# A change to a kernel

A Trainium2 kernel in Tile for eight cores. Each change is traced through the code before it is run; then its result is given, and at the end why.

## The inputs

From the reference program:

~~~python
kernel_name = 'mk_seq_preln_d1_jaxref_r8_99ad74'
_drawn_inputs = setup_float32
def setup_float32(seed: int=0):
    np.random.seed(seed)
    _w = jnp.asarray
    def _L0_attn_setup():
        import jax, jax.numpy as jnp
        import numpy as np
        import math
        HIDDEN = 512
        NUM_HEADS = 32
        HEAD_DIM = HIDDEN // NUM_HEADS
        SCALE = 1.0 / HEAD_DIM
        def _alibi_slopes(n_heads: int) -> np.ndarray:
            cp2 = 2 ** math.floor(math.log2(n_heads))
            base = 2 ** (-2 ** (-(math.log2(cp2) - 3)))
            slopes = base ** np.arange(1, cp2 + 1, dtype=np.float32)
            if cp2 != n_heads:
                extra_base = 2 ** (-2 ** (-(math.log2(2 * cp2) - 3)))
                n_rem = min(cp2, n_heads - cp2)
                extra = extra_base ** np.arange(1, 1 + 2 * n_rem, 2, dtype=np.float32)
                slopes = np.concatenate([slopes, extra])
            return slopes.astype(np.float32)
        key = jax.random.key(0)
        k1, k2, k3, k4, k5 = jax.random.split(key, 5)
        B, S = (2, 256)
        return {'hidden_states': jax.random.normal(k1, (B, S, HIDDEN), dtype=jnp.float32), 'w_attn': jax.random.normal(k2, (HIDDEN, 3 * HIDDEN), dtype=jnp.float32) * 0.02, 'b_attn': jnp.zeros((3 * HIDDEN,), dtype=jnp.float32), 'w_proj': jax.random.normal(k3, (HIDDEN, HIDDEN), dtype=jnp.float32) * 0.02, 'b_proj': jnp.zeros((HIDDEN,), dtype=jnp.float32)}
    _L0_attn_in = _L0_attn_setup()
    def _L0_ffn_setup():
        import jax, jax.numpy as jnp
        import numpy as np
        HIDDEN = 512
        INTER = 1376
        key = jax.random.key(0)
        k0, k1, k2, k3 = jax.random.split(key, 4)
        scale_h = 1.0 / np.sqrt(HIDDEN)
        scale_i = 1.0 / np.sqrt(INTER)
        return {'x': jax.random.normal(k0, (4, 32, HIDDEN), dtype=jnp.float32), 'w_gate': jax.random.normal(k1, (INTER, HIDDEN), dtype=jnp.float32) * scale_h, 'w_up': jax.random.normal(k2, (INTER, HIDDEN), dtype=jnp.float32) * scale_h, 'w_down': jax.random.normal(k3, (HIDDEN, INTER), dtype=jnp.float32) * scale_i}
    _L0_ffn_in = _L0_ffn_setup()
    _d = {'L0_attn_hidden_states': _L0_attn_in['hidden_states'], 'L0_attn_w_attn': _L0_attn_in['w_attn'], 'L0_attn_b_attn': _L0_attn_in['b_attn'], 'L0_attn_w_proj': _L0_attn_in['w_proj'], 'L0_attn_b_proj': _L0_attn_in['b_proj'], 'L0_ffn_w_gate': _L0_ffn_in['w_gate'], 'L0_ffn_w_up': _L0_ffn_in['w_up'], 'L0_ffn_w_down': _L0_ffn_in['w_down']}
    _x0 = _d['L0_attn_hidden_states']
    _d['L0_attn_hidden_states'] = jax.random.normal(jax.random.fold_in(jax.random.key(0), 1), (4, 512, 512), dtype=_x0.dtype)
    del _x0
    return _d
def setup_float32(seed=0):
    import zlib
    import numpy as np
    out = dict(_drawn_inputs(seed))
    spreads = {'L0_attn_b_attn': (0.0, 0.1), 'L0_attn_b_proj': (0.0, 0.1)}
    factors = {}
    for name, (base, spread) in spreads.items():
        noise = np.random.default_rng([zlib.crc32(name.encode()), seed]).standard_normal(out[name].shape)
        drawn = base * np.exp(spread * noise) if base else spread * noise
        out[name] = jnp.asarray(drawn.astype(out[name].dtype))
    for name, factor in factors.items():
        out[name] = (out[name] * factor).astype(out[name].dtype)
    return out
def setup_inputs():
    return {k: jnp.asarray(v).astype(jnp.bfloat16) for k, v in setup_float32(0).items()}
~~~

## The kernel

This version passes the check below. Parts that the changes do not touch are left out, as marked.

~~~python
import numpy as np
import ml_dtypes
import concourse.bass as bass
import concourse.tile as tile
from concourse import mybir
from concourse.kernels.custom_comms.operand import get_peer_info
from concourse.libnrt import PhysicalAddress, logical_to_physical_core_id
F32 = mybir.dt.float32
BF16 = mybir.dt.bfloat16
ACT = mybir.ActivationFunctionType
ALU = mybir.AluOpType
PSUM = bass.MemoryType.PSUM
ENG = mybir.EngineType
S, H, NH, HD, P = 512, 512, 32, 16, 128
NL = 16
NIT = 11
VC = 17
LIMIT = 15.0
WIDE = 12
EPS = 1e-5
GROUP = [list(range(8))]
UNITS = (
# ... lines 23 to 25 left out
def input_shard_spec():
    batch = ("core_a", "core_b")
    return {
        "L0_attn_hidden_states": (batch, None, None),
        "L0_ffn_w_gate": (None, batch),
        "L0_ffn_w_up": (None, batch),
        "L0_ffn_w_down": (batch, None),
    }
def _slopes():
    return ((2.0 ** (-0.25)) ** np.arange(1, NH + 1, dtype=np.float64)).reshape(2, 1, NL)
def _decay_table():
    sl = _slopes()
    p = np.arange(P).reshape(1, P, 1)
    lift = np.maximum(0.0, 127.0 * sl - 43.0)
    tab = np.zeros((2, P, 5, NL))
    tab[:, :, 0, :] = np.exp(sl * (p - 127) + lift)
    for d in range(1, 4):
        tab[:, :, d, :] = np.exp(-128.0 * d * sl)
    tab[:, :, 4, :] = sl
    return tab.astype(np.float32)
def _rel_table():
    q = np.arange(S).reshape(S, 1)
    k = np.arange(S).reshape(1, S)
    rel = np.where(k <= q, (k - q).astype(np.float64), -1e30)
    return rel.reshape(4, P, S).astype(np.float32)
# ... lines 51 to 58 left out
    rows = np.arange(P)
# ... lines 60 to 65 left out
def _head_blocks():
    m = np.zeros((P, 8), dtype=np.float32)
    for p in range(P):
        m[p, p // 16] = 1.0 / 16.0
    return m.astype(ml_dtypes.bfloat16)
def _head_masks():
    m = np.zeros((P, 2), dtype=np.float32)
    for p in range(P):
        m[p, (p // 16) % 2] = 1.0 / 16.0
    return m
def vidx(d, kt):
    return (0, 4, 7, 9)[d] + kt
def peer(arm, rank):
    dst = PhysicalAddress.from_phys(
        logical_to_physical_core_id(arm.logical - arm.logical % 8 + rank, 0), node_id=arm.pa.node_id
    )
    info = get_peer_info(arm.pa, dst)
    return {"pid": info.peer_pid, "routing_id": info.peer_routing_id, "dma_engine_mask": info.peer_dma_mask}
def lanes(arm, rank):
    return bin(peer(arm, rank)["dma_engine_mask"]).count("1")
def kernel(tc, ins, outs):
# ... lines 87 to 100 left out
    with (
        tc.tile_pool(name="const", bufs=1) as cp,
        tc.tile_pool(name="work", bufs=2) as wp,
        tc.tile_pool(name="prob", bufs=20) as pp,
        tc.tile_pool(name="psc", bufs=2, space=PSUM) as psc,
        tc.tile_pool(name="psa", bufs=2, space=PSUM) as psa,
        tc.tile_pool(name="psv", bufs=2, space=PSUM) as psv,
    ):
        xt = cp.tile([P, 4, H], BF16, name="xt")
        xv = x[0].rearrange("(t p) h -> t p h", p=P)
        for t in range(4):
            (nc.sync if t % 2 == 0 else nc.scalar).dma_start(out=xt[:, t, :], in_=xv[t])
        ident = cp.tile([P, P], BF16, name="ident")
        nc.scalar.dma_start(out=ident[:], in_=ident_d[:])
        mhalf = cp.tile([P, 2], F32, name="mhalf")
        nc.vector.memset(mhalf[:], -0.5)
        scr = cp.tile([P, 2], F32, name="scr")
        nc.scalar.activation(out=scr[:], in_=mhalf[:], func=ACT.Exp)
        par = nc.sync.snap(nc.sync.partition_id() % 2)
        wq = cp.tile([P, 4, 3, 2 * P], BF16, name="wq")
        wq_v = w_attn.rearrange("(k p) (j two c) -> two p k j c", p=P, j=3, two=2)
        wg_n = cp.tile([P, 6, P], BF16, name="wg_n")
        wu_n = cp.tile([P, 6, P], BF16, name="wu_n")
        wd_n = cp.tile([P, 768], BF16, name="wd_n")
        brow = cp.tile([1, 6, P], BF16, name="brow")
        wtab = cp.tile([P, 5, NL], F32, name="wtab")
# ... lines 127 to 136 left out
        hm = cp.tile([P, 2], F32, name="hm")
# ... lines 138 to 143 left out
        xres = cp.tile([P, 2, H], BF16, name="xres")
# ... lines 145 to 147 left out
        wpj = cp.tile([P, 4, H], BF16, name="wpj")
        nc.sync.dma_start(out=wpj[:], in_=w_proj.rearrange("(k p) h -> p k h", p=P))
        bpr = cp.tile([1, H], BF16, name="bpr")
        nc.sync.dma_start(out=bpr[:], in_=b_proj[:].unsqueeze(0))
        km = cp.tile([P, 2, 4, S], BF16, name="km")
        warm = cp.tile([P, 512], BF16, name="warm")
        nc.vector.memset(warm[:], 0.0)
        nc.gpsimd.memset(km[:, 1].bitcast(F32), 0.0)
        one = cp.tile([1, P], BF16, name="one")
        nc.vector.memset(one[:], 1.0)
        nc.vector.memset(km[:, 0].bitcast(F32), 0.0)
        vp = cp.tile([P, 10, NL, VC], BF16, name="vp")
        blk = cp.tile([P, 8], BF16, name="blk")
        nc.sync.dma_start(out=blk[:], in_=blk_d[:])
        wgt = cp.tile([P, 8, 768], BF16, name="wgt")
        wud = cp.tile([P, 8, 1536], BF16, name="wud")
        xatt = [cp.tile([P, 2, 2, P], BF16, name=f"xatt{c}") for c in range(2)]
        yall = [cp.tile([P, 8, H], BF16, name="yall0")] + [cp.tile([P, 8, H // 2], BF16, name=f"yall1{h}") for h in range(2)]
        att = [cp.tile([P, 2, 2, P], BF16, name=f"att{c}") for c in range(2)]
        for t in yall[1:]:
            nc.gpsimd.memset(t[:].bitcast(F32), 0.0)
        def stoke(n):
            wu = psa.tile([P, 512], F32, name="wu", tag="acc")
            for _ in range(n):
                nc.tensor.matmul(wu[:], lhsT=warm[:, 0:P], rhs=warm[:], start=True, stop=True)
        stoke(11)
        xnT = cp.tile([P, 4, S], BF16, name="xnT")
        xst = cp.tile([P, 3, 6], F32, name="xst")
        xmv = cp.tile([P, 4, 2], F32, name="xmv")
        xsl = cp.tile([P, 8], F32, name="xsl")
        xrs = [cp.tile([P, 2], F32, name=f"xrs{u}") for u in range(2)]
        def mv_x(tt):
            return xsl[:, 0:2] if tt == 1 else xmv[:, tt, :]
        def stats_x(tt):
            st = xst[:, tt, :] if tt < 3 else xsl[:, 0:6]
            nc.vector.bn_stats(out=st, in_=xt[:, tt, :])
            nc.vector.bn_aggr(out=mv_x(tt), in_=st)
            u, t = divmod(tt, 2)
            nc.vector.tensor_scalar_add(out=xrs[u][:, t : t + 1], in0=mv_x(tt)[:, 1:2], scalar1=EPS)
        def rstd_x(u):
            nc.gpsimd.tensor_tensor(out=xrs[u][:], in0=xrs[u][:], in1=mhalf[:], op=ALU.pow)
        xn_of = {}
        def norm_x(tt):
            u, t = divmod(tt, 2)
            xn = wp.tile([P, H], BF16, name="xn", tag="xn", bufs=4)
            nc.vector.tensor_scalar(
                out=xn[:], in0=xt[:, tt, :], scalar1=mv_x(tt)[:, 0:1], scalar2=xrs[u][:, t : t + 1], op0=ALU.subtract,
                op1=ALU.mult,
            )
            xn_of[tt] = xn
        def transpose_x(tt, pool, tag):
            xn = xn_of[tt]
            pt = pool.tile([P, 4, P], BF16, name="pt", tag=tag)
            for k in range(4):
                nc.tensor.transpose(pt[:, k, :], xn[:, k * P : (k + 1) * P], ident[:])
            (nc.vector.tensor_copy if tt == 0 else nc.scalar.copy)(out=xnT[:, :, tt * P : (tt + 1) * P], in_=pt[:])
        qm = cp.tile([P, 2, 2, S], BF16, name="qm")
        kT = cp.tile([P, 2, S], BF16, name="kT")
        peak = cp.tile([P, 2, 2, 2], F32, name="peak")
        def spread(i, put):
            for g in range(4):
                rows = slice(32 * g, 32 * g + 32)
                put(km[rows, i, g, :], rows, i)
        bcol = cp.tile([P, 8], F32, name="bcol")
        def bias_columns():
            pb = psa.tile([P, 6], F32, name="pbc", tag="acc")
            for n in range(6):
                nc.tensor.matmul(pb[:, n : n + 1], lhsT=brow[0:1, n, :], rhs=one[:, 0:1], start=True, stop=True)
            nc.scalar.copy(out=bcol[:, 0:6], in_=pb[:])
            nc.scalar.activation(out=bcol[:, 6:8], in_=pb[:, 0:2], func=ACT.Abs)
        def qk_proj(u, i):
            pq = psv.tile([P, 256], F32, name="pq", tag="pv")
            pk = psa.tile([P, 256], F32, name="pk", tag="acc")
            toks = slice(256 * u, 256 * u + 256)
            for j, dst in ((0, pq), (1, pk)):
                for k in range(4):
                    nc.tensor.matmul(
                        dst[:], lhsT=wq[:, k, j, i * P : (i + 1) * P], rhs=xnT[:, k, toks], start=k == 0, stop=k == 3
                    )
            (nc.vector.tensor_copy if (u, i) == (0, 1) else nc.scalar.copy)(out=kT[:, i, toks], in_=pk[:])
            nc.vector.scalar_tensor_tensor(
                out=qm[:, i, :, toks],
                in0=pq[:].unsqueeze(1).to_broadcast([P, 2, 256]),
                scalar=bcol[:, i : i + 1],
                in1=hm[:].unsqueeze(2).to_broadcast([P, 2, 256]),
                op0=ALU.add,
                op1=ALU.mult,
            )
            for j, src in ((0, pq), (1, pk)):
                nc.vector.tensor_reduce(
                    out=peak[:, u, j, i : i + 1], in_=src[:], axis=mybir.AxisListType.X, op=ALU.max,
                    apply_absolute_value=True,
                )
        def bound():
            top = cp.tile([P, 2], F32, name="top")
            prod = cp.tile([P, 2, 2], BF16, name="prod")
            okf = cp.tile([1, 33], F32, name="okf")
            oki = cp.tile([1, 1], mybir.dt.int32, name="oki")
            nc.vector.tensor_tensor(out=top[:], in0=peak[:, 0, 1, :], in1=peak[:, 1, 1, :], op=ALU.max)
            nc.vector.tensor_tensor(
                out=peak[:, :, 0, :], in0=peak[:, :, 0, :], in1=bcol[:, 6:8].unsqueeze(1).to_broadcast([P, 2, 2]),
                op=ALU.add,
            )
            nc.vector.tensor_tensor(
                out=prod[:], in0=peak[:, :, 0, :], in1=top[:].unsqueeze(1).to_broadcast([P, 2, 2]), op=ALU.mult
            )
            pb = psa.tile([1, 32], F32, name="pb", tag="acc")
            for n in range(4):
                nc.tensor.matmul(
                    pb[:, 8 * n : 8 * n + 8], lhsT=prod[:, n // 2, n % 2 : n % 2 + 1], rhs=blk[:], start=True, stop=True
                )
            nc.vector.tensor_scalar(
                out=okf[:, 0:32], in0=pb[:], scalar1=LIMIT, scalar2=1.0, op0=ALU.is_le, op1=ALU.min, accum_out=okf[:, 32:33]
            )
            nc.vector.tensor_copy(out=oki[:], in_=okf[:, 32:33])
            return oki
        def v_proj(kt, pool, tag):
            pv = pool.tile([P, 2 * P], F32, name="pvp", tag=tag)
            for k in range(4):
                nc.tensor.matmul(
                    pv[:], lhsT=xnT[:, k, kt * P : (kt + 1) * P], rhs=wq[:, k, 2, :], start=k == 0, stop=k == 3
                )
            return pv
        def v_store(kt, pv):
            nc.vector.tensor_tensor(
                out=vp[:, vidx(0, kt), :, 0:16],
                in0=pv[:].rearrange("p (h d) -> p h d", h=NL),
                in1=wtab[:, 0, :].unsqueeze(2).to_broadcast([P, NL, 16]),
                op=ALU.mult,
            )
        def v_scale(d, kt):
            nc.gpsimd.tensor_tensor(
                out=vp[:, vidx(d, kt), :, :],
                in0=vp[:, vidx(0, kt), :, :],
                in1=wtab[:, d, :].unsqueeze(2).to_broadcast([P, NL, VC]),
                op=ALU.mult,
            )
        mine = cp.tile([P, 768], BF16, name="mine")
        mined = cp.tile([P, 1536], BF16, name="mined")
        def weight_prep(j, pool, tag):
            src = (wg_n, wu_n, wd_n)[j]
            pt = pool.tile([P, 6, P], BF16, name="wt", tag=tag)
            for m in range(6):
                blk = src[:, m, :] if j < 2 else src[:, m * P : (m + 1) * P]
                nc.tensor.transpose(pt[:, m, :], blk, ident[:])
            return pt
        def weight_copy(j, pt):
            dst = mined[:, (j - 1) * 768 : j * 768] if j > 0 else mine[:]
            nc.vector.tensor_copy(out=dst, in_=pt[:].rearrange("p m q -> p (m q)"))
        def weight_send(cc, dst, src, sem, local):
            inc = cc.remote_dma_broadcast_einops(
                dst[:], src[:], remote_sem=sem, repeat="R p f -> S p R f", local_sem=local
            )
            cc.wait_inc(sem, inc, acquire=[dst[:]])
        def scores(c, kind, i, kt, gp, wide):
            sc = psc.tile([P, 2, 512], F32, name="sc", tag="sc")
            parts = [(i, 2 * c, 2, 0)] if kind == "full" else [(0, kt, 1, 0), (1, kt, 1, 256)]
            for ii, t, n, o in parts:
                for g in range(2):
                    rg = 2 * gp + g
                    cols = slice(kt * P, (kt + 1) * P)
                    rows = slice(0, P) if wide else slice(32 * rg, 32 * rg + 32)
                    nc.tensor.matmul(
                        sc[:, g, o : o + 256 * n],
                        lhsT=km[:, ii, rg, cols] if wide else kT[rows, ii, cols],
                        rhs=qm[rows, ii, :, t * P : (t + n) * P],
                        start=True,
                        stop=True,
                    )
            pt = pp.tile([P, 2, 2, 2, P], BF16, name="pt", tag="pt")
            nc.scalar.activation(out=pt[:].rearrange("p g t h q -> p (g t h q)"), in_=sc[:].rearrange("p g f -> p (g f)"), func=ACT.Exp)
            if kt >= 2 * c:
                dg = pt[:].rearrange("p g h t q -> p (g h) t q")[:, :, 0, :] if kind == "full" else pt[:].rearrange("p g i h q -> p (g i h) q")
                nc.gpsimd.affine_select(
                    out=dg, in_=dg, pattern=[[0, dg.shape[1]], [1, P]], compare_op=ALU.is_ge, fill=0.0, base=0,
                    channel_multiplier=-1,
                )
            return pt
        pvt = {}
        seen = {}
        def attend(c, kind, i, kt, gp, pt):
            total = (2 * c + 1) * 16 + 8
            parts = [(i, 2 * c, 0), (i, 2 * c + 1, 1)] if kind == "full" else [(0, kt, 0), (1, kt, 1)]
            for ii, t, s in parts:
                if (c, ii) not in pvt:
                    pvt[c, ii] = psv.tile([P, 2, 8, VC], F32, name="pv", tag="pv")
                    seen[c, ii] = 0
                for g in range(2):
                    for hh in range(2):
                        h = 2 * (2 * gp + g) + hh
                        n = seen[c, ii] = seen[c, ii] + 1
                        nc.tensor.matmul(
                            pvt[c, ii][:, t - 2 * c, h, :],
                            lhsT=pt[:, g, hh, s, :] if kind == "full" else pt[:, g, s, hh, :],
                            rhs=vp[:, vidx(t - kt, kt), 8 * ii + h, :],
                            start=n == 1,
                            stop=n == total,
                        )
                if seen[c, ii] == total:
                    normalize(c, ii, pvt[c, ii])
        def normalize(c, i, pv):
            rd = wp.tile([P, 2, 8], F32, name="rd", tag="rd")
            nc.vector.reciprocal(out=rd[:], in_=pv[:, :, :, 16])
            nc.vector.tensor_tensor(
                out=att[c][:, :, i, :].rearrange("p t (h d) -> p t h d", d=HD),
                in0=pv[:, :, :, 0:HD],
                in1=rd[:].unsqueeze(3).to_broadcast([P, 2, 8, HD]),
                op=ALU.mult,
            )
        def exchange(cc, c, parts, sem, local):
            n = 0
            for arm in tc.SwitchCoreId([ENG.Pool], n=128):
                r = arm.logical % 8
                pr = r % 2
                to = peer(arm, r ^ 1)
                n = 0
                for i in parts:
                    cc.remote_dma(xatt[c][:, pr, i, :], att[c][:, 1 - pr, i, :], remote_sem=sem, local_sem=local, **to)
                    n += lanes(arm, r ^ 1)
                for i in parts:
                    nc.gpsimd.tensor_copy(out=xatt[c][:, pr, i, :], in_=att[c][:, pr, i, :])
                cc.wait_inc(
                    local, n, acquire_for_writing=[att[c][:, 1 - pr, i, :] for i in parts], block_collective=True
                )
            cc.wait_inc(sem, n, acquire=[xatt[c][:, h, i, :] for h in range(2) for i in parts])
        sent = {}
        def send_out(cc, piece, y, sem, rows, cols, queues):
            sent[piece] = y
            dst = yall[piece]
            src_v = dst[:].rearrange("p (b two) h -> two p b h", two=2)
            dst_v = out[:, rows, cols].rearrange("b (two p) h -> two p b h", two=2)
            def store():
                for two in range(2):
                    queues[two].dma_start(out=dst_v[two], in_=src_v[two])
            for arm in tc.SwitchCoreId([ENG.Pool] + ([ENG.SP] if piece == 0 else []), n=128):
# ... lines 383 to 387 left out
                if r == 0:
                    tot = 0
                    for s in range(8):
# ... lines 391 to 393 left out
                        tot += bin(get_peer_info(pa, arm.pa).peer_dma_mask).count("1")
                    cc.wait_inc(sem, tot, acquire=[dst[:]])
                    if piece == 0:
                        store()
                if piece == 2:
                    for p in (1, 2):
                        cc.wait_inc(
                            cc.sems[12 + p], lanes(arm, 0), acquire_for_writing=[sent[p][:]], block_collective=True
                        )
            if piece > 0:
                store()
        def post(cc, c, pp_, pg_, width):
            pool, tag = pp_
            po = pool.tile([P, 512], F32, name="po", tag=tag)
# ... lines 408 to 410 left out
            attnT = wp.tile([P, 4, P], BF16, name="attnT", tag="attnT")
            for part in ((0, 1),) if c == 0 else ((0,), (1,)):
                n0, nn = 2 * part[0], 2 * len(part)
                pt = pool.tile([P, 4, P], BF16, name="ptp", tag=tag)
# ... lines 415 to 431 left out
            st = wp.tile([P, 6], F32, name="st", tag="stb")
            mv = wp.tile([P, 2], F32, name="mv", tag="mvb")
            rs = wp.tile([P, 1], F32, name="rs", tag="rsb")
            xn = wp.tile([P, H], BF16, name="xn2", tag="xn2")
            x1 = wp.tile([P, H], F32, name="x1", tag="x1")
# ... lines 437 to 444 left out
            pt = pool.tile([P, 4, P], BF16, name="pt2", tag=tag)
            x2T = wp.tile([P, 4, P], BF16, name="x2T", tag="x2T")
# ... lines 447 to 461 left out
            hT = wp.tile([P, NIT, P], BF16, name="hT", tag="hT")
            b0 = 0
            for nb in (2, 2, 2, 2, 2, 1) if c == 0 else (4, 4, 2, 1):
                if c == 1 and nb <= 2:
                    pg = psv.tile([P, 2, 2, P], F32, name="pgs", tag="pv")
                else:
                    pg = pool.tile([P, 2, width, P], F32, name="pg", tag=tag)
# ... lines 469 to 483 left out
                th = wp.tile([P, 4, P], F32, name="th", tag="th")
# ... lines 485 to 493 left out
            for hcol in range(ncol):
                js = 4 // ncol
                pd = psa.tile([P, js, P], F32, name="pd", tag="acc")
                for it in range(NIT):
                    half, m = (0, it) if it < 5 else (1, it - 5)
                    nc.tensor.matmul(
                        pd[:],
                        lhsT=hT[:, it, :],
                        rhs=wud[:].rearrange("p (j two) f -> p j two f", two=2)[
                            :, js * hcol : js * hcol + js, half, 768 + m * P : 768 + m * P + P
                        ],
# ... lines 505 to 509 left out
                y = wp.tile([P, w], BF16, name="y", tag=f"y{c}")
# ... lines 511 to 515 left out
                send_out(
                    cc, piece, y, cc.sems[5 + piece], slice(2 * c * P, (2 * c + 2) * P),
                    slice(hcol * w, hcol * w + w), [nc.sync, nc.scalar if piece == 2 else nc.sync],
                )
        def pump(gen, n):
            for _ in range(n):
                if next(gen, "end") == "end":
                    return
        todo = [(c, *un, gp) for c in range(2) for un in UNITS[c] for gp in range(2)]
        made = []
        done = [0]
        def produce(n):
            for _ in range(n):
                if len(made) < len(todo):
                    made.append(scores(*todo[len(made)], len(made) >= WIDE))
        def consume(n):
            for _ in range(n):
                attend(*todo[done[0]], made[done[0]])
                done[0] += 1
        pv23 = []
        def exact():
            vraw = cp.tile([P, 4, NL, HD], BF16, name="vraw")
            slow = cp.tile([P, 4, NL, VC], BF16, name="slow")
            rw = cp.tile([P, NL], F32, name="rw")
            rel = cp.tile([P, S], F32, name="rel")
            sb = cp.tile([P, S], F32, name="sb")
            pr = cp.tile([P, S], BF16, name="pr")
            prT = cp.tile([P, 4, P], BF16, name="prT")
            qs = cp.tile([P, P], BF16, name="qs")
            ks = cp.tile([P, S], BF16, name="ks")
            vs = cp.tile([P, 4, HD], BF16, name="vs")
            tiny = cp.tile([P, 4], F32, name="tiny")
            nc.vector.memset(slow[:], 1.0)
            for kt in (2, 3):
                nc.vector.tensor_copy(out=vraw[:, kt], in_=pv23[kt - 2][:].rearrange("p (h d) -> p h d", d=HD))
            for kt in range(2):
                nc.vector.reciprocal(out=rw[:], in_=vp[:, vidx(0, kt), :, 16])
                nc.vector.tensor_tensor(
                    out=vraw[:, kt], in0=vp[:, vidx(0, kt), :, 0:HD], in1=rw[:].unsqueeze(2).to_broadcast([P, NL, HD]),
                    op=ALU.mult,
                )
            for i in range(2):
                spread(i, lambda dst, rows, i: nc.vector.tensor_copy(out=dst, in_=kT[rows, i, :]))
            with tc.For_i(0, 4) as t:
                nc.sync.dma_start(out=rel[:], in_=rel_d[bass.ds(t, 1)].squeeze(0))
                with tc.For_i(0, 2) as i, tc.For_i(0, 4) as g, tc.For_i(0, 2) as hh:
                    one = [bass.ds(i, 1), bass.ds(g, 1), bass.ds(hh, 1)]
                    nc.vector.tensor_copy(
                        out=qs[:],
                        in_=qm[:].rearrange("p i h (t q) -> p i h t q", q=P)[:, one[0], one[2], bass.ds(t, 1), :]
                        .squeeze(3).squeeze(2).squeeze(1),
                    )
                    nc.vector.tensor_copy(out=ks[:], in_=km[:, one[0], one[1], :].squeeze(2).squeeze(1))
                    nc.vector.tensor_copy(
                        out=vs[:],
                        in_=vraw[:].rearrange("p k (i g h) d -> p i g h k d", i=2, h=2)[:, one[0], one[1], one[2]]
                        .squeeze(3).squeeze(2).squeeze(1),
                    )
# ... lines 574 to 578 left out
                    ps = psc.tile([P, S], F32, name="xs", tag="sc")
# ... lines 580 to 589 left out
                    px = psc.tile([P, 4, P], BF16, name="px", tag="sc")
                    for kt in range(4):
                        nc.tensor.transpose(px[:, kt, :], pr[:, kt * P : (kt + 1) * P], ident[:])
                    nc.vector.tensor_copy(out=prT[:], in_=px[:])
                    po = psc.tile([P, HD], F32, name="xo", tag="sc")
                    for kt in range(4):
                        nc.tensor.matmul(
                            po[:], lhsT=prT[:, kt, :], rhs=vs[:, kt, :], start=kt == 0, stop=kt == 3
                        )
                    nc.vector.reciprocal(out=tiny[:, 2:3], in_=tiny[:, 1:2])
                    nc.vector.tensor_scalar(
                        out=slow[:].rearrange("p t (i g h) d -> p t i g h d", i=2, h=2)[
                            :, bass.ds(t, 1), one[0], one[1], one[2], 0:HD
                        ].squeeze(4).squeeze(3).squeeze(2).squeeze(1),
                        in0=po[:], scalar1=tiny[:, 2:3], scalar2=None, op0=ALU.mult,
                    )
            nc.sync.dma_start(out=kT[:].rearrange("p i (t k) -> p i t k", t=4), in_=kcode_d[:])
            nc.sync.dma_start(out=qm[:].rearrange("p i h (t q) -> p i h t q", q=P), in_=qcode_d[:])
            nc.vector.memset(vp[:, 4:10], 0.0)
            nc.vector.memset(wtab[:, 1:4, :], 0.0)
            nc.vector.memset(wtab[:, 0, :], 1.0)
            for kt in (2, 3):
                nc.vector.tensor_copy(
                    out=pv23[kt - 2][:].rearrange("p (h d) -> p h d", d=HD), in_=slow[:, kt, :, 0:HD]
                )
            nc.vector.memset(mined[:], 0.0)
            nc.vector.tensor_copy(out=vp[:, 0:4], in_=slow[:])
            for t in range(2):
                for i in range(2):
                    nc.vector.tensor_copy(
                        out=att[0][:, t, i, :].rearrange("p (h d) -> p h d", d=HD), in_=slow[:, t, 8 * i : 8 * i + 8, 0:HD]
                    )
            for (c, kind, i, kt, gp), pt in list(zip(todo, made))[done[0] :]:
                nc.vector.memset(pt[:], 0.0)
                if kt >= 2 * c:
                    for s in range(1 if kind == "full" else 2):
                        for g in range(2):
                            nc.vector.tensor_copy(
                                out=pt[:, g, :, s, :] if kind == "full" else pt[:, g, s], in_=ident[:].unsqueeze(1).to_broadcast([P, 2, P])
                            )
        with tc.collective(
            replica_groups=GROUP,
            shared_outs=[wgt[:], wud[:], xatt[0][:], xatt[1][:]] + [t[:] for t in yall],
            sems=15,
        ) as cc:
            for tt in range(2):
                stats_x(tt)
            rstd_x(0)
            stats_x(2)
            for tt in range(2):
                norm_x(tt)
            stats_x(3)
            rstd_x(1)
            nc.gpsimd.tensor_copy(
                out=vp[:, 0:4, :, 16], in_=wtab[:, 0, :].unsqueeze(1).to_broadcast([P, 4, NL])
            )
            for t in range(2):
                transpose_x(t, psc, "sc")
                stoke(1)
            bias_columns()
            qk_proj(0, 0)
            produce(2)
            qk_proj(0, 1)
            produce(1)
            for t in range(2, 4):
                norm_x(t)
            weight_copy(0, weight_prep(0, psv, "pv"))
            weight_send(cc, wgt, mine, cc.sems[0], cc.sems[8])
            produce(1)
            v_store(0, v_proj(0, psa, "acc"))
            v_scale(1, 0)
            produce(1)
            v_store(1, v_proj(1, psa, "acc"))
            for t in range(2, 4):
                transpose_x(t, psa, "acc")
            produce(1)
            qk_proj(1, 0)
            produce(1)
            qk_proj(1, 1)
            produce(1)
            with tc.high_priority():
                oki = bound()
            consume(4)
            produce(1)
            consume(2)
            for d, kt in ((2, 0), (1, 1), (3, 0), (2, 1)):
                v_scale(d, kt)
            pv23.append(v_proj(2, psa, "acc"))
            produce(1)
            pv23.append(v_proj(3, psa, "acc"))
            wt = [weight_prep(j, psv, "pv") for j in (1, 2)]
            safe = nc.values_load(oki[0:1, 0:1], min_val=0, max_val=1)
            with tc.If(safe == 0):
                exact()
            exchange(cc, 0, [0, 1], cc.sems[2], cc.sems[10])
            first = post(cc, 0, (psa, "acc"), (psa, "acc"), 2)
            last = post(cc, 1, (psv, "pv"), (psc, "sc"), 4)
            produce(2)
            for j in (1, 2):
                weight_copy(j, wt[j - 1])
            weight_send(cc, wud, mined, cc.sems[1], cc.sems[9])
            v_store(2, pv23[0])
            v_store(3, pv23[1])
            v_scale(1, 2)
            for i in range(2):
                spread(i, lambda dst, rows, i: nc.vector.tensor_copy(out=dst, in_=kT[rows, i, :]))
            for n in (1, 1, 0, 1, 1, 1, 1, 1):
                consume(1)
                produce(1)
                pump(first, n)
            exchange(cc, 1, [0], cc.sems[3], cc.sems[11])
            for n in (2, 2, 2, 2, 1, 0):
                produce(1)
                consume(1)
                pump(first, n)
            with tc.high_priority():
                pump(last, 1)
            exchange(cc, 1, [1], cc.sems[4], cc.sems[12])
            for s, src in enumerate((mine, mined)):
                cc.wait_inc(
                    cc.sems[8 + s], nc.gpsimd.remote_dma_broadcast_local_sem_inc,
                    acquire_for_writing=[src[:]], block_collective=True,
                )
            nc.gpsimd.memset(wud[0:32].rearrange("p (j two) f -> p j two f", two=2)[:, :, 1, 768:896], 0.0)
            with tc.high_priority():
                pump(last, 1)
            pump(first, 3)
            with tc.high_priority():
                pump(last, 1)
            pump(first, 3)
            with tc.high_priority():
                pump(last, 1)
            pump(first, 1000)
            pump(last, 1000)
~~~

## The check

Each version is built for the chip and then run in the instruction-level simulator with its race detector on. The run must end, and the outputs must be finite and agree with the reference within bounds. A version can fail by a data race, a semaphore race, a deadlock, NaN or inf, wrong values, a read of memory that it has not written, or a refusal by the build. The simulator fills memory that was never written with NaN and refuses most reads of bytes that still belong to an earlier tile. Tile gives a tile its slot at its first write; tiles of one tag take their slots in the order in which the code first writes them, while other ready work may be reordered; a deadlock over slots is found when the kernel is built. The race detector takes semaphore waits and drains, with what follows from them, as order. Queue order serves between TensorE's matmuls and transposes, except in the row-tile case below; on another engine it does not order a compute instruction's write after an earlier compute instruction's read, whatever the distance. It also counts as data races, when nothing orders them, two engines on one PSUM bank and 32-partition quadrant, reads included; two matmuls from different row tiles of one tiling mode into one bank and quadrant; and two Pool instructions in which different Q7 cores both read or both write the same 16 partitions, the cores being counted from each operand's start partition. A wait on an engine's compute instruction covers its earlier compute instructions. Most reads of SBUF or PSUM bytes last written under another tensor's name are refused, padding included.

## Change 1, to the kernel above

~~~diff
--- before.py
+++ after.py
@@ -170,20 +170,15 @@
             wu = psa.tile([P, 512], F32, name="wu", tag="acc")
             for _ in range(n):
                 nc.tensor.matmul(wu[:], lhsT=warm[:, 0:P], rhs=warm[:], start=True, stop=True)
-        stoke(11)
         xnT = cp.tile([P, 4, S], BF16, name="xnT")
-        xst = cp.tile([P, 3, 6], F32, name="xst")
+        xst = cp.tile([P, 4, 6], F32, name="xst")
         xmv = cp.tile([P, 4, 2], F32, name="xmv")
-        xsl = cp.tile([P, 8], F32, name="xsl")
         xrs = [cp.tile([P, 2], F32, name=f"xrs{u}") for u in range(2)]
-        def mv_x(tt):
-            return xsl[:, 0:2] if tt == 1 else xmv[:, tt, :]
         def stats_x(tt):
-            st = xst[:, tt, :] if tt < 3 else xsl[:, 0:6]
-            nc.vector.bn_stats(out=st, in_=xt[:, tt, :])
-            nc.vector.bn_aggr(out=mv_x(tt), in_=st)
+            nc.vector.bn_stats(out=xst[:, tt, :], in_=xt[:, tt, :])
+            nc.vector.bn_aggr(out=xmv[:, tt, :], in_=xst[:, tt, :])
             u, t = divmod(tt, 2)
-            nc.vector.tensor_scalar_add(out=xrs[u][:, t : t + 1], in0=mv_x(tt)[:, 1:2], scalar1=EPS)
+            nc.vector.tensor_scalar_add(out=xrs[u][:, t : t + 1], in0=xmv[:, tt, 1:2], scalar1=EPS)
         def rstd_x(u):
             nc.gpsimd.tensor_tensor(out=xrs[u][:], in0=xrs[u][:], in1=mhalf[:], op=ALU.pow)
         xn_of = {}
@@ -191,16 +186,21 @@
             u, t = divmod(tt, 2)
             xn = wp.tile([P, H], BF16, name="xn", tag="xn", bufs=4)
             nc.vector.tensor_scalar(
-                out=xn[:], in0=xt[:, tt, :], scalar1=mv_x(tt)[:, 0:1], scalar2=xrs[u][:, t : t + 1], op0=ALU.subtract,
+                out=xn[:], in0=xt[:, tt, :], scalar1=xmv[:, tt, 0:1], scalar2=xrs[u][:, t : t + 1], op0=ALU.subtract,
                 op1=ALU.mult,
             )
             xn_of[tt] = xn
-        def transpose_x(tt, pool, tag):
-            xn = xn_of[tt]
-            pt = pool.tile([P, 4, P], BF16, name="pt", tag=tag)
-            for k in range(4):
-                nc.tensor.transpose(pt[:, k, :], xn[:, k * P : (k + 1) * P], ident[:])
-            (nc.vector.tensor_copy if tt == 0 else nc.scalar.copy)(out=xnT[:, :, tt * P : (tt + 1) * P], in_=pt[:])
+        def transpose_x(tts, pool, tag):
+            pt = pool.tile([P, len(tts), 4, P], BF16, name="pt", tag=tag)
+            for n, tt in enumerate(tts):
+                for k in range(4):
+                    nc.tensor.transpose(pt[:, n, k, :], xn_of[tt][:, k * P : (k + 1) * P], ident[:])
+            return pt
+        def transpose_copy(tts, pt, put):
+            put(
+                out=xnT[:, :, tts[0] * P : (tts[-1] + 1) * P].rearrange("p k (t q) -> p t k q", q=P),
+                in_=pt[:],
+            )
         qm = cp.tile([P, 2, 2, S], BF16, name="qm")
         kT = cp.tile([P, 2, S], BF16, name="kT")
         peak = cp.tile([P, 2, 2, 2], F32, name="peak")
@@ -215,29 +215,35 @@
                 nc.tensor.matmul(pb[:, n : n + 1], lhsT=brow[0:1, n, :], rhs=one[:, 0:1], start=True, stop=True)
             nc.scalar.copy(out=bcol[:, 0:6], in_=pb[:])
             nc.scalar.activation(out=bcol[:, 6:8], in_=pb[:, 0:2], func=ACT.Abs)
-        def qk_proj(u, i):
-            pq = psv.tile([P, 256], F32, name="pq", tag="pv")
-            pk = psa.tile([P, 256], F32, name="pk", tag="acc")
+        acc = {}
+        def proj(j, u, i):
+            dst = acc[j, u, i] = (psv, psa)[j].tile([P, 256], F32, name="pqk", tag=("pv", "acc")[j])
             toks = slice(256 * u, 256 * u + 256)
-            for j, dst in ((0, pq), (1, pk)):
-                for k in range(4):
-                    nc.tensor.matmul(
-                        dst[:], lhsT=wq[:, k, j, i * P : (i + 1) * P], rhs=xnT[:, k, toks], start=k == 0, stop=k == 3
-                    )
-            (nc.vector.tensor_copy if (u, i) == (0, 1) else nc.scalar.copy)(out=kT[:, i, toks], in_=pk[:])
+            for k in range(4):
+                nc.tensor.matmul(
+                    dst[:], lhsT=wq[:, k, j, i * P : (i + 1) * P], rhs=xnT[:, k, toks], start=k == 0, stop=k == 3
+                )
+        def k_store(u, i):
+            nc.scalar.copy(out=kT[:, i, 256 * u : 256 * u + 256], in_=acc[1, u, i][:])
+        def q_store(u, i):
+            pq = acc[0, u, i]
             nc.vector.scalar_tensor_tensor(
-                out=qm[:, i, :, toks],
+                out=qm[:, i, :, 256 * u : 256 * u + 256],
                 in0=pq[:].unsqueeze(1).to_broadcast([P, 2, 256]),
                 scalar=bcol[:, i : i + 1],
                 in1=hm[:].unsqueeze(2).to_broadcast([P, 2, 256]),
                 op0=ALU.add,
                 op1=ALU.mult,
             )
-            for j, src in ((0, pq), (1, pk)):
-                nc.vector.tensor_reduce(
-                    out=peak[:, u, j, i : i + 1], in_=src[:], axis=mybir.AxisListType.X, op=ALU.max,
-                    apply_absolute_value=True,
-                )
+            nc.vector.tensor_reduce(
+                out=peak[:, u, 0, i : i + 1], in_=pq[:], axis=mybir.AxisListType.X, op=ALU.max,
+                apply_absolute_value=True,
+            )
+        def k_peak(u):
+            nc.vector.tensor_reduce(
+                out=peak[:, u, 1, :], in_=kT[:, :, 256 * u : 256 * u + 256], axis=mybir.AxisListType.X, op=ALU.max,
+                apply_absolute_value=True,
+            )
         def bound():
             top = cp.tile([P, 2], F32, name="top")
             prod = cp.tile([P, 2, 2], BF16, name="prod")
@@ -314,6 +320,8 @@
                         start=True,
                         stop=True,
                     )
+            return sc
+        def prob(c, kind, i, kt, gp, sc):
             pt = pp.tile([P, 2, 2, 2, P], BF16, name="pt", tag="pt")
             nc.scalar.activation(out=pt[:].rearrange("p g t h q -> p (g t h q)"), in_=sc[:].rearrange("p g f -> p (g f)"), func=ACT.Exp)
             if kt >= 2 * c:
@@ -522,17 +530,18 @@
                 if next(gen, "end") == "end":
                     return
         todo = [(c, *un, gp) for c in range(2) for un in UNITS[c] for gp in range(2)]
-        made = []
+        made, raw = [], []
         done = [0]
-        def produce(n):
+        def sc(n=1):
             for _ in range(n):
-                if len(made) < len(todo):
-                    made.append(scores(*todo[len(made)], len(made) >= WIDE))
-        def consume(n):
+                raw.append(scores(*todo[len(raw)], len(raw) >= WIDE))
+        def ex(n=1):
+            for _ in range(n):
+                made.append(prob(*todo[len(made)], raw[len(made)]))
+        def at(n=1):
             for _ in range(n):
                 attend(*todo[done[0]], made[done[0]])
                 done[0] += 1
-        pv23 = []
         def exact():
             vraw = cp.tile([P, 4, NL, HD], BF16, name="vraw")
             slow = cp.tile([P, 4, NL, VC], BF16, name="slow")
@@ -547,7 +556,12 @@
             tiny = cp.tile([P, 4], F32, name="tiny")
             nc.vector.memset(slow[:], 1.0)
             for kt in (2, 3):
-                nc.vector.tensor_copy(out=vraw[:, kt], in_=pv23[kt - 2][:].rearrange("p (h d) -> p h d", d=HD))
+                pv = psc.tile([P, 2 * P], F32, name="xv", tag="sc")
+                for k in range(4):
+                    nc.tensor.matmul(
+                        pv[:], lhsT=xnT[:, k, kt * P : (kt + 1) * P], rhs=wq[:, k, 2, :], start=k == 0, stop=k == 3
+                    )
+                nc.vector.tensor_copy(out=vraw[:, kt], in_=pv[:].rearrange("p (h d) -> p h d", d=HD))
             for kt in range(2):
                 nc.vector.reciprocal(out=rw[:], in_=vp[:, vidx(0, kt), :, 16])
                 nc.vector.tensor_tensor(
@@ -608,11 +622,12 @@
             nc.vector.memset(vp[:, 4:10], 0.0)
             nc.vector.memset(wtab[:, 1:4, :], 0.0)
             nc.vector.memset(wtab[:, 0, :], 1.0)
+            nc.vector.memset(xnT[:, :, 256:512], 0.0)
             for kt in (2, 3):
+                nc.vector.tensor_copy(out=xnT[:, kt - 2, kt * P : (kt + 1) * P], in_=ident[:])
                 nc.vector.tensor_copy(
-                    out=pv23[kt - 2][:].rearrange("p (h d) -> p h d", d=HD), in_=slow[:, kt, :, 0:HD]
-                )
-            nc.vector.memset(mined[:], 0.0)
+                    out=wq[:, kt - 2, 2, :].rearrange("p (h d) -> p h d", d=HD), in_=slow[:, kt, :, 0:HD]
+                )
             nc.vector.tensor_copy(out=vp[:, 0:4], in_=slow[:])
             for t in range(2):
                 for i in range(2):
@@ -632,92 +647,132 @@
             shared_outs=[wgt[:], wud[:], xatt[0][:], xatt[1][:]] + [t[:] for t in yall],
             sems=15,
         ) as cc:
-            for tt in range(2):
-                stats_x(tt)
-            rstd_x(0)
-            stats_x(2)
-            for tt in range(2):
-                norm_x(tt)
-            stats_x(3)
-            rstd_x(1)
-            nc.gpsimd.tensor_copy(
-                out=vp[:, 0:4, :, 16], in_=wtab[:, 0, :].unsqueeze(1).to_broadcast([P, 4, NL])
-            )
-            for t in range(2):
-                transpose_x(t, psc, "sc")
-                stoke(1)
-            bias_columns()
-            qk_proj(0, 0)
-            produce(2)
-            qk_proj(0, 1)
-            produce(1)
-            for t in range(2, 4):
-                norm_x(t)
-            weight_copy(0, weight_prep(0, psv, "pv"))
-            weight_send(cc, wgt, mine, cc.sems[0], cc.sems[8])
-            produce(1)
-            v_store(0, v_proj(0, psa, "acc"))
-            v_scale(1, 0)
-            produce(1)
-            v_store(1, v_proj(1, psa, "acc"))
-            for t in range(2, 4):
-                transpose_x(t, psa, "acc")
-            produce(1)
-            qk_proj(1, 0)
-            produce(1)
-            qk_proj(1, 1)
-            produce(1)
-            with tc.high_priority():
+            with tc.manual_schedule(engines={ENG.PE, ENG.Activation, ENG.DVE, ENG.Pool}):
+                vcopy, scopy = nc.vector.tensor_copy, nc.scalar.copy
+                for tt in range(2):
+                    stats_x(tt)
+                rstd_x(0)
+                stats_x(2)
+                for tt in range(2):
+                    norm_x(tt)
+                stoke(11)
+                p0 = transpose_x([0], psc, "sc")
+                p1 = transpose_x([1], psc, "sc")
+                transpose_copy([0], p0, vcopy)
+                transpose_copy([1], p1, scopy)
+                stats_x(3)
+                rstd_x(1)
+                nc.gpsimd.tensor_copy(
+                    out=vp[:, 0:4, :, 16], in_=wtab[:, 0, :].unsqueeze(1).to_broadcast([P, 4, NL])
+                )
+                bias_columns()
+                proj(1, 0, 0)
+                proj(0, 0, 0)
+                k_store(0, 0)
+                q_store(0, 0)
+                proj(1, 0, 1)
+                proj(0, 0, 1)
+                sc(2)
+                k_store(0, 1)
+                ex(2)
+                for tt in range(2, 4):
+                    norm_x(tt)
+                q_store(0, 1)
+                wt = weight_prep(0, psa, "acc")
+                p2 = transpose_x([2, 3], psa, "acc")
+                transpose_copy([2, 3], p2, vcopy)
+                sc()
+                weight_copy(0, wt)
+                weight_send(cc, wgt, mine, cc.sems[0], cc.sems[8])
+                k_peak(0)
+                ex()
+                proj(1, 1, 0)
+                sc()
+                ex()
+                proj(0, 1, 0)
+                k_store(1, 0)
+                q_store(1, 0)
+                sc()
+                ex()
+                pv = v_proj(0, psa, "acc")
+                v_store(0, pv)
+                v_scale(1, 0)
+                sc()
+                ex()
+                proj(1, 1, 1)
+                k_store(1, 1)
+                proj(0, 1, 1)
+                q_store(1, 1)
+                sc()
+                k_peak(1)
+                ex()
                 oki = bound()
-            consume(4)
-            produce(1)
-            consume(2)
-            for d, kt in ((2, 0), (1, 1), (3, 0), (2, 1)):
-                v_scale(d, kt)
-            pv23.append(v_proj(2, psa, "acc"))
-            produce(1)
-            pv23.append(v_proj(3, psa, "acc"))
-            wt = [weight_prep(j, psv, "pv") for j in (1, 2)]
-            safe = nc.values_load(oki[0:1, 0:1], min_val=0, max_val=1)
-            with tc.If(safe == 0):
-                exact()
-            exchange(cc, 0, [0, 1], cc.sems[2], cc.sems[10])
-            first = post(cc, 0, (psa, "acc"), (psa, "acc"), 2)
-            last = post(cc, 1, (psv, "pv"), (psc, "sc"), 4)
-            produce(2)
-            for j in (1, 2):
-                weight_copy(j, wt[j - 1])
-            weight_send(cc, wud, mined, cc.sems[1], cc.sems[9])
-            v_store(2, pv23[0])
-            v_store(3, pv23[1])
-            v_scale(1, 2)
-            for i in range(2):
-                spread(i, lambda dst, rows, i: nc.vector.tensor_copy(out=dst, in_=kT[rows, i, :]))
-            for n in (1, 1, 0, 1, 1, 1, 1, 1):
-                consume(1)
-                produce(1)
-                pump(first, n)
-            exchange(cc, 1, [0], cc.sems[3], cc.sems[11])
-            for n in (2, 2, 2, 2, 1, 0):
-                produce(1)
-                consume(1)
-                pump(first, n)
-            with tc.high_priority():
+                pv = v_proj(1, psa, "acc")
+                v_store(1, pv)
+                at(4)
+                sc()
+                ex()
+                at(2)
+                safe = nc.values_load(oki[0:1, 0:1], min_val=0, max_val=1)
+                with tc.If(safe == 0):
+                    exact()
+                exchange(cc, 0, [0, 1], cc.sems[2], cc.sems[10])
+                first = post(cc, 0, (psa, "acc"), (psa, "acc"), 2)
+                last = post(cc, 1, (psv, "pv"), (psc, "sc"), 4)
+                sc()
+                ex()
+                wt1 = weight_prep(1, psa, "acc")
+                weight_copy(1, wt1)
+                for d, kt in ((2, 0), (3, 0)):
+                    v_scale(d, kt)
+                sc()
+                ex()
+                pv = v_proj(2, psa, "acc")
+                v_store(2, pv)
+                at(1)
+                sc()
+                ex()
+                pv = v_proj(3, psa, "acc")
+                v_store(3, pv)
+                wt2 = weight_prep(2, psa, "acc")
+                weight_copy(2, wt2)
+                weight_send(cc, wud, mined, cc.sems[1], cc.sems[9])
+                for d, kt in ((1, 1), (2, 1), (1, 2)):
+                    v_scale(d, kt)
+                at(1)
+                sc()
+                ex()
+                for i in range(2):
+                    spread(i, lambda dst, rows, i: nc.vector.tensor_copy(out=dst, in_=kT[rows, i, :]))
+                pump(first, 1)
+                at(1)
+                sc()
+                ex()
+                at(1)
+                pump(first, 1)
+                for n in (0, 0, 1, 1, 1, 1, 0):
+                    sc()
+                    ex()
+                    at(1)
+                    pump(first, n)
+                exchange(cc, 1, [0], cc.sems[3], cc.sems[11])
+                pump(first, 1)
+                at(1)
+                pump(first, 1)
+                at(1)
+                exchange(cc, 1, [1], cc.sems[4], cc.sems[12])
+                for j, src in enumerate((mine, mined)):
+                    cc.wait_inc(
+                        cc.sems[8 + j], nc.gpsimd.remote_dma_broadcast_local_sem_inc,
+                        acquire_for_writing=[src[:]], block_collective=True,
+                    )
+                nc.gpsimd.memset(wud[0:32].rearrange("p (j two) f -> p j two f", two=2)[:, :, 1, 768:896], 0.0)
                 pump(last, 1)
-            exchange(cc, 1, [1], cc.sems[4], cc.sems[12])
-            for s, src in enumerate((mine, mined)):
-                cc.wait_inc(
-                    cc.sems[8 + s], nc.gpsimd.remote_dma_broadcast_local_sem_inc,
-                    acquire_for_writing=[src[:]], block_collective=True,
-                )
-            nc.gpsimd.memset(wud[0:32].rearrange("p (j two) f -> p j two f", two=2)[:, :, 1, 768:896], 0.0)
-            with tc.high_priority():
+                pump(first, 4)
                 pump(last, 1)
-            pump(first, 3)
-            with tc.high_priority():
+                pump(first, 4)
                 pump(last, 1)
-            pump(first, 3)
-            with tc.high_priority():
+                pump(first, 4)
                 pump(last, 1)
-            pump(first, 1000)
-            pump(last, 1000)
+                pump(first, 1000)
+                pump(last, 1000)
~~~

### Trace

1. The hunks in the diff's order.
 - `stoke(11)` moves later. `xsl` goes, `xst` grows to `[P, 4, 6]`, and `mv_x` becomes direct indexing of `xmv`.
 - `transpose_x` takes a list of token tiles and returns the PSUM tile; `transpose_copy` evacuates it into `xnT`.
 - `qk_proj` splits into `proj`, `k_store`, `q_store` and `k_peak`, on tags "pv" and "acc". The key peak is now read from `kT`.
 - `scores` returns `sc`; a new `prob` does the Exp and mask into tag "pt".
 - `produce`/`consume` become `sc`, `ex`, `at`; the cap `if len(made) < len(todo)` goes.
 - `exact` recomputes V in `psc` and patches `xnT` and `wq` instead of `pv23`; the memset of `mined` goes.
 - The main body is reordered under `tc.manual_schedule` for PE, Activation, DVE and Pool.

2. Statistics. `xst[:, tt, :]` and `xmv[:, tt, :]` for tt = 0..3 fit four rows each. `bn_stats` and `bn_aggr` write them before `norm_x` reads `xmv[:, tt, 0:1]`. `rstd_x(0)` follows tt = 0, 1 and `rstd_x(1)` follows tt = 2, 3. All four rows have writers.

3. Transposes. `p0` and `p1` are `[P, 1, 4, P]` BF16, 1 KiB; `p2` is `[P, 2, 4, P]`, 2 KiB, exactly one bank. Each innermost run is 128 two-byte elements, so every pair is one aligned word. The copy views `xnT` as `p t k q`, which matches the PSUM tile. This closes.

4. Does fixed engine order deadlock on "acc" (two slots)? The first writes run: `wu`, `pbc`, K(0,0), K(0,1), weight 0, `p2`, K(1,0), V0, K(1,1), `pb`, V1, weight 1, V2, V3, weight 2.
 It is enough that for each of them the tile two places earlier is drained by earlier code. K(0,1) needs `pbc`, read in `bias_columns`. Weight 0 needs K(0,0), drained by `k_store(0, 0)`. `p2` needs K(0,1), drained by `k_store(0, 1)`. K(1,0) takes the slot of `p2`, drained by `transpose_copy([2, 3], p2, vcopy)` ahead of `weight_copy(0, wt)`.
 V0 can take the slot of weight 0, drained by `weight_copy(0, wt)`, and K(1,1) needs K(1,0). `pb` needs V0, V1 needs K(1,1), weight 1 needs `pb`, V2 needs V1, V3 needs weight 1, and weight 2 needs V2. Every drain is earlier in the code. No cycle in the printed part.

5. Tag "pv": Q(0,0), Q(0,1), Q(1,0), Q(1,1), then `pvt[0,*]`, then `pvt[1,*]`. `q_store(0, 0)` precedes `proj(0, 1, 0)`, and `q_store(0, 1)` precedes `proj(0, 1, 1)`. `pvt[0,*]` starts in `at(4)`, after `q_store(1, 1)`. `pvt[1,*]` starts after the two `normalize` calls of c = 0.
 Tag "sc": `p0` and `p1` are copied before `sc(2)`; afterwards each `sc()` has an `ex()` behind it before the next one. `exact` allocates its `psc` tiles only when all raw scores are consumed. No deadlock appears. The slot order inside `post` is left out.

6. `exact`: after the memset, `xnT[:, kt - 2, kt * P : (kt + 1) * P]` is the identity and `wq[:, kt - 2, 2, :]` holds `slow[:, kt]`. `v_proj(2)` then sums one nonzero k, which yields the slow values, and `wtab[:, 0]` is 1. `mined` is fully written by the later `weight_copy(1, wt1)` and `weight_copy(2, wt2)` before its send. This closes.

7. How many items must be attended? `attend` issues 8 matmuls per item: a full item gives 2·2·2 to one `ii`, a diagonal one gives 4 to each of two. `total` is 24 per `ii` for c = 0 and 56 for c = 1. That is 48 + 112 = 160 matmuls, hence 20 items. The old code agrees: `consume` ran 4 + 2 + 8 + 6 = 20.

8. Count of `sc()` in the new code. Before the `If`: 2 + 1 + 1 + 1 + 1 + 1 = 7, then 1 after `at(4)`, so 8. After it: one following `last = post(...)`, one after the `v_scale` pair, one after V2, one after the three `v_scale` calls, and one after `spread` and its `at(1)`, giving 13. The loop over `(0, 0, 1, 1, 1, 1, 0)` adds 7: 20. `ex` matches with 20. The removed cap is therefore harmless, and `pp` has 20 slots. Items from index 12 are wide, and `spread` stands before item 12.

9. Count of `at`. Before the `If`: 4 + 2 = 6, which completes c = 0. After it: one following `v_store(2, pv)` makes 7; one after the `v_scale` loop, 8; one after `pump(first, 1)`, 9; one after the next `ex()`, 10. The loop of seven gives 17. Then `exchange(cc, 1, [0], ...)`, `at(1)` 18, `pump(first, 1)`, `at(1)` 19, and `exchange(cc, 1, [1], ...)`. The sum is 19, and no later `at` exists. Item 19 is produced and exponentiated but never attended.

10. Which half stays open? In the passing code `exchange(cc, 1, [0], ...)` followed 14 consumed items, so `normalize(1, 0)` had run within items 6 to 13. Reaching 56 for `ii` = 0 takes six full items and the two diagonal ones, which are exactly those eight. Items 14 to 19 are therefore the six full items of `ii` = 1.
 With item 19 missing, `seen[1, 1]` ends at 8 + 5·8 = 48, not 56. The test `if seen[c, ii] == total:` never holds, and `normalize(1, 1, ...)` is never issued.

11. Does anything else write `att[1][:, :, 1, :]`? `exact` writes only `att[0]`. `normalize` is the only printed writer of `att[1]`, called only from `attend`. `post` could attend an item itself only if it had done so in the passing code, where `consume` already covered all 20. The bytes stay unwritten.

12. Who reads them? `exchange(cc, 1, [1], ...)` runs `cc.remote_dma(xatt[c][:, pr, i, :], att[c][:, 1 - pr, i, :], ...)` and `nc.gpsimd.tensor_copy(out=xatt[c][:, pr, i, :], in_=att[c][:, pr, i, :])` with c = 1, i = 1. Both source halves are never-written bytes of a `const` tile. This follows on every schedule and every core.

13. Remaining places. `k_peak` reads `kT`, the rounded K; its effect on `bound` is small. Item 6 is attended before `v_scale(1, 1)`, `v_scale(2, 1)` and `v_scale(1, 2)`. Whether it needs those rows depends on `UNITS`, which is left out. If it does, that is an earlier read of unwritten `vp`, of the same class.

14. Weighing: slots and orders close in the printed lines, while the count of 19 against 20 does not. The certain fault is the read of `att[1][:, :, 1, :]`, which nothing has written. If the simulator lets the read through, the NaN fill would travel to the output. The forecast is a read of never-written memory.

Verdict before the run: it reads memory that it has not written, or goes out of bounds (chance of passing: 3 in 100).

### Result

The version read memory that it had not written, or went out of bounds.

~~~text
concourse.bass_interp.WorkerFailure: Worker process crashed during simulation: 3 (exit code 1), 4 (exit code 1), 5 (exit code 1), 6 (exit code 1)
Worker 3 raised RuntimeError: Attempt to read data for sbuf tensor att1_166 (id: 33) accessed memory that's uninitialized
(The other workers' errors are in this exception's `raised`, and on stderr.)
~~~

## Trying a fix

Steps 9 to 12 found this: `att1_166` on worker 3 is `att[1]`, whose half for `i` = 1 waits for a `normalize` that 19 attended items never trigger. The repair must attend item 19 before `exchange(cc, 1, [1], ...)`; every operand is ready there.

~~~diff
--- before.py
+++ after.py
@@ -761,4 +761,5 @@
                 pump(first, 1)
                 at(1)
+                at(1)
                 exchange(cc, 1, [1], cc.sems[4], cc.sems[12])
                 for j, src in enumerate((mine, mined)):
~~~

The calls of `at` now sum to 20, so `seen[1, 1]` reaches 56 and `normalize(1, 1, ...)` writes the missing half before the exchange. The added call takes no new slot of tag "pv" or "pt": `pvt[1, 1]` is live and the last `pt` exists. The build already passed its slot search. What remains is a fault after this exchange that the crash hid, in the left-out lines of `post` or in the order of `UNITS`. Chance of passing: 82 in 100.

The patched version passed the check.

The run confirms that the twentieth `at` was what the version lacked; the patched version was not run on a chip. The patch cures the fault by issuing the missing matmuls and `normalize`. It adds no wait beyond their own data dependences and gives up no part of the change. Either `at(1)` after `exchange(cc, 1, [0], ...)` could have become `at(2)` instead. The forecast's doubt about `post` and `UNITS` guessed at left-out lines; no such fault showed.

## Why change 1 failed

The rule is that a step which fires at an exact count needs all of its calls: `if seen[c, ii] == total:` is the only way to `normalize`. It comes from the code; the message shows the unwritten read. Before the change, the `consume` calls summed to 20 and protected these lines.

A chip would be harmed as well (not run): that half of the attention would be whatever SBUF held, one of its two token tiles sent to the peer and the other copied into this core's `xatt[1]`.

The trace in hindsight. Steps 7 to 12 decided it, and their counts hold.

Step 10 inferred the order of the c = 1 items, since `UNITS` is left out, from the passing kernel's exchange after 14 consumed items. The patched version keeps the half `i` = 0 exchange after 17 attended items and passes, which agrees with that order but does not test it.

Step 13 left open whether item 6 reads unwritten rows of `vp`. The patched version keeps those lines and passes, so the simulator found no such read there. The doubt about slot order in `post` in step 5 is settled the same way: the patched version builds and ends.

To carry over. When a reschedule replaces capped or looped calls by hand-placed ones, total each kind of call against the work list; here a finishing step that fires only at an exact count was silently dropped by one missing call.
